# Recurrent matmuls of both LSTM layers moved from fp32 to split 16-bit operands (three bf16 weight parts, fp16 high and low state), with new scaling and handshakes

A Trainium2 kernel in raw Bass, reviewed for correctness before it was run.

## The reference

~~~python
import numpy as np
import jax
import jax.numpy as jnp
def _softmax(x, axis=-1):
    return jax.nn.softmax(x, axis=axis)
def _gelu(x):
    return jax.nn.gelu(x, approximate=True)
def _silu(x):
    return jax.nn.silu(x)
def _sigmoid(x):
    return jax.nn.sigmoid(x)
def _layernorm(x, axis=-1, eps=1e-05):
    m = jnp.mean(x, axis=axis, keepdims=True)
    v = jnp.var(x, axis=axis, keepdims=True)
    return (x - m) / jnp.sqrt(v + eps)
def _scatter_add(tgt, idx, src, axis=0):
    return tgt.at[idx].add(src)
def _segment_sum(src, seg, n):
    return jax.ops.segment_sum(src, seg, n)
kernel_name = 'mk_adaln_attn_ffn_d1_seqx_r8_466056'
def setup_inputs(seed: int=0):
    np.random.seed(seed)
    _w = jnp.asarray
    def _rec_inputs():
        import jax
        import jax.numpy as jnp
        _rk = jax.random.key(seed)
        x = -0.0003929 + 0.9999 * jax.random.normal(jax.random.fold_in(_rk, 1), (16, 128, 128), jnp.float32)
        _lenS = 128 - jax.random.randint(jax.random.fold_in(_rk, 7), (16,), 0, max(1, 128 // 4) + 1, jnp.int32)
        _lenS2 = 128 - jax.random.randint(jax.random.fold_in(_rk, 8), (16,), 0, max(1, 128 // 4) + 1, jnp.int32)
        cond_1024 = 0.00513981 + 1.0024 * jax.random.normal(jax.random.fold_in(_rk, 11), (16, 128), jnp.float32)
        return (x, cond_1024)
    x, cond_1024 = _rec_inputs()
    def _L0_cond_setup():
        import jax, jax.numpy as jnp
        import numpy as np
        D = 128
        H = 128
        key = jax.random.key(seed)
        k1, k2, k3, k4 = jax.random.split(key, 4)
        x = jax.random.normal(k1, (32, 64, D), dtype=jnp.float32)
        h0 = jax.random.normal(k2, (32, H), dtype=jnp.float32)
        Wx = jax.random.normal(k3, (D, 4 * H), dtype=jnp.float32) / jnp.sqrt(float(D))
        Wh = jax.random.normal(k4, (H, 4 * H), dtype=jnp.float32) / jnp.sqrt(float(H))
        b = jnp.zeros((4 * H,), dtype=jnp.float32)
        return {'x': x, 'h0': h0, 'Wx': Wx, 'Wh': Wh, 'b': b}
    _L0_cond_all = _L0_cond_setup()
    _L0_cond_in = {k: v for k, v in _L0_cond_all.items() if k in ('Wx', 'Wh', 'b')}
    del _L0_cond_all
    def _L0_attn_setup():
        import jax, jax.numpy as jnp
        import numpy as np
        import math
        IN_DIM = 128
        LATENT_DIM = 32
        OUT_DIM = 128
        def _kaiming(key, fan_out, fan_in):
            std = math.sqrt(2.0 / fan_in)
            return jax.random.normal(key, (fan_out, fan_in), dtype=jnp.float32) * std
        key = jax.random.key(seed)
        kx, kt, kp, kg = jax.random.split(key, 4)
        x = jax.random.normal(kx, (8, 512, IN_DIM), dtype=jnp.float32)
        W_theta = _kaiming(kt, LATENT_DIM, IN_DIM)
        W_phi = _kaiming(kp, LATENT_DIM, IN_DIM)
        W_g = _kaiming(kg, OUT_DIM, IN_DIM)
        return {'x': x, 'W_theta': W_theta, 'W_phi': W_phi, 'W_g': W_g}
    _L0_attn_all = _L0_attn_setup()
    _L0_attn_in = {k: v for k, v in _L0_attn_all.items() if k in ('W_theta', 'W_phi', 'W_g')}
    del _L0_attn_all
    def _L0_cond2_setup():
        import jax, jax.numpy as jnp
        import numpy as np
        import math
        N, T, D, H = (64, 64, 128, 128)
        key = jax.random.key(seed)
        k1, k2, k3, k4 = jax.random.split(key, 4)
        x = jax.random.normal(k1, (N, T, D), dtype=jnp.float32)
        h0 = jax.random.normal(k2, (N, H), dtype=jnp.float32)
        Wx = jax.random.normal(k3, (D, 4 * H), dtype=jnp.float32) / math.sqrt(D)
        Wh = jax.random.normal(k4, (H, 4 * H), dtype=jnp.float32) / math.sqrt(H)
        b = jnp.zeros((4 * H,), dtype=jnp.float32)
        return {'x': x, 'h0': h0, 'Wx': Wx, 'Wh': Wh, 'b': b}
    _L0_cond2_all = _L0_cond2_setup()
    _L0_cond2_in = {k: v for k, v in _L0_cond2_all.items() if k in ('Wx', 'Wh', 'b')}
    del _L0_cond2_all
    def _L0_ffn_setup():
        import jax, jax.numpy as jnp
        import numpy as np
        HIDDEN = 128
        INTER = 512
        key = jax.random.key(seed)
        k1, k2, k3, k4, k5 = jax.random.split(key, 5)
        hidden_states = jax.random.normal(k1, (4, 256, HIDDEN), dtype=jnp.float32)
        W1 = jax.random.normal(k2, (HIDDEN, INTER), dtype=jnp.float32) * (1.0 / np.sqrt(HIDDEN))
        b1 = jax.random.normal(k3, (INTER,), dtype=jnp.float32) * 0.02
        W2 = jax.random.normal(k4, (INTER, HIDDEN), dtype=jnp.float32) * (1.0 / np.sqrt(INTER))
        b2 = jax.random.normal(k5, (HIDDEN,), dtype=jnp.float32) * 0.02
        return {'hidden_states': hidden_states, 'W1': W1, 'b1': b1, 'W2': W2, 'b2': b2}
    _L0_ffn_all = _L0_ffn_setup()
    _L0_ffn_in = {k: v for k, v in _L0_ffn_all.items() if k in ('W1', 'b1', 'W2', 'b2')}
    del _L0_ffn_all
    return {'x': x, 'cond_1024': cond_1024, 'L0_cond_Wx': _L0_cond_in['Wx'], 'L0_cond_Wh': _L0_cond_in['Wh'], 'L0_cond_b': _L0_cond_in['b'], 'L0_attn_W_theta': _L0_attn_in['W_theta'], 'L0_attn_W_phi': _L0_attn_in['W_phi'], 'L0_attn_W_g': _L0_attn_in['W_g'], 'L0_cond2_Wx': _L0_cond2_in['Wx'], 'L0_cond2_Wh': _L0_cond2_in['Wh'], 'L0_cond2_b': _L0_cond2_in['b'], 'L0_ffn_W1': _L0_ffn_in['W1'], 'L0_ffn_b1': _L0_ffn_in['b1'], 'L0_ffn_W2': _L0_ffn_in['W2'], 'L0_ffn_b2': _L0_ffn_in['b2']}
def reference(x, cond_1024, L0_cond_Wx, L0_cond_Wh, L0_cond_b, L0_attn_W_theta, L0_attn_W_phi, L0_attn_W_g, L0_cond2_Wx, L0_cond2_Wh, L0_cond2_b, L0_ffn_W1, L0_ffn_b1, L0_ffn_W2, L0_ffn_b2):
    import jax
    import jax.numpy as jnp
    def _L0_cond_ref(x, h0, Wx, Wh, b):
        import jax, jax.numpy as jnp
        import numpy as np
        D = 128
        H = 128
        Hdim = h0.shape[1]
        x_proj = jnp.einsum('ntd,df->ntf', x, Wx) + b
        def step(carry, xp_t):
            prev_h, prev_c = carry
            h_bar = xp_t + prev_h @ Wh
            i = jax.nn.sigmoid(h_bar[:, 0:Hdim])
            f = jax.nn.sigmoid(h_bar[:, Hdim:2 * Hdim])
            o = jax.nn.sigmoid(h_bar[:, 2 * Hdim:3 * Hdim])
            g = jnp.tanh(h_bar[:, 3 * Hdim:4 * Hdim])
            next_c = f * prev_c + i * g
            next_h = o * jnp.tanh(next_c)
            return ((next_h, next_c), next_h)
        c0 = jnp.zeros_like(h0)
        xs = jnp.swapaxes(x_proj, 0, 1)
        _, hs = jax.lax.scan(step, (h0, c0), xs)
        return jnp.swapaxes(hs, 0, 1)
    def _L0_attn_ref(x, W_theta, W_phi, W_g):
        import jax, jax.numpy as jnp
        import numpy as np
        import math
        IN_DIM = 128
        LATENT_DIM = 32
        OUT_DIM = 128
        def _kaiming(key, fan_out, fan_in):
            std = math.sqrt(2.0 / fan_in)
            return jax.random.normal(key, (fan_out, fan_in), dtype=jnp.float32) * std
        theta_x = jnp.einsum('bnf,lf->bnl', x, W_theta)
        phi_x = jnp.einsum('bnf,lf->bnl', x, W_phi)
        fun_g_x = jnp.einsum('bnf,of->bno', x, W_g)
        scale = 1.0 / math.sqrt(IN_DIM)
        att = jnp.einsum('bnl,bml->bnm', theta_x, phi_x) * scale
        return jnp.einsum('bnm,bmo->bno', att, fun_g_x)
    def _L0_cond2_ref(x, h0, Wx, Wh, b):
        import jax, jax.numpy as jnp
        import numpy as np
        import math
        N, T, D, H = (64, 64, 128, 128)
        Hdim = h0.shape[1]
        c0 = jnp.zeros_like(h0)
        xW = jnp.einsum('ntd,dk->tnk', x, Wx) + b
        def step(carry, xw_t):
            prev_h, prev_c = carry
            a = xw_t + prev_h @ Wh
            i = jax.nn.sigmoid(a[:, :Hdim])
            f = jax.nn.sigmoid(a[:, Hdim:2 * Hdim])
            o = jax.nn.sigmoid(a[:, 2 * Hdim:3 * Hdim])
            g = jnp.tanh(a[:, 3 * Hdim:])
            next_c = f * prev_c + i * g
            next_h = o * jnp.tanh(next_c)
            return ((next_h, next_c), next_h)
        _, hs = jax.lax.scan(step, (h0, c0), xW)
        return jnp.transpose(hs, (1, 0, 2))
    def _L0_ffn_ref(hidden_states, W1, b1, W2, b2):
        import jax, jax.numpy as jnp
        import numpy as np
        HIDDEN = 128
        INTER = 512
        h = jax.nn.relu(jnp.einsum('bsh,hi->bsi', hidden_states, W1) + b1)
        return jnp.einsum('bsi,ih->bsh', h, W2) + b2
    x = x + _L0_attn_ref(_L0_cond_ref(x, cond_1024, L0_cond_Wx, L0_cond_Wh, L0_cond_b), L0_attn_W_theta, L0_attn_W_phi, L0_attn_W_g)
    x = x + _L0_ffn_ref(_L0_cond2_ref(x, cond_1024, L0_cond2_Wx, L0_cond2_Wh, L0_cond2_b), L0_ffn_W1, L0_ffn_b1, L0_ffn_W2, L0_ffn_b2)
    return x
_drawn_inputs = setup_inputs
def setup_inputs(seed=0):
    import zlib
    import numpy as np
    out = dict(_drawn_inputs(seed))
    spreads = {'L0_cond_b': (0.0, 0.1), 'L0_cond2_b': (0.0, 0.294)}
    factors = {'L0_ffn_b1': 4.233, 'L0_ffn_b2': 2.885}
    for name, (base, spread) in spreads.items():
        noise = np.random.default_rng([zlib.crc32(name.encode()), seed]).standard_normal(out[name].shape)
        drawn = base * np.exp(spread * noise) if base else spread * noise
        out[name] = jnp.asarray(drawn.astype(out[name].dtype))
    for name, factor in factors.items():
        out[name] = (out[name] * factor).astype(out[name].dtype)
    return out
~~~

## The kernel before

This version passed the check below.

~~~python
import math
from contextlib import ExitStack
import concourse.bass as bass
from concourse import mybir
def build(nc, x, cond, l1_wx, l1_wh, l1_b, w_theta, w_phi, w_g,
          l2_wx, l2_wh, l2_b, f_w1, f_b1, f_w2, f_b2, out):
    f32 = mybir.dt.float32
    ALU = mybir.AluOpType
    ACT = mybir.ActivationFunctionType
    NB, T, D = x.shape
    H = D
    LAT = w_theta.shape[0]
    P = 128
    CH = P // NB
    NCH = T // CH
    ITER = NCH // 2
    STEPS = 2 * CH
    NJ = f_w1.shape[1] // P
    FILL = 2
    GI, GF, GO, GG = range(4)
    FIG = [GG, GF, GI]
    SC_OUT = 1.0 / math.sqrt(D) / 8.0
    ctx = ExitStack()
    with ctx:
        def sb(name, shape, dt=f32):
            return ctx.enter_context(nc.sbuf_tensor(name, shape, dt))
        def ps(name):
            return ctx.enter_context(nc.psum_tensor(name, [P, 512], f32))
        def sem(name):
            return ctx.enter_context(nc.semaphore(name))
        x_rows = sb("x_rows", [P, NCH, D])
        xT = sb("xT", [P, NCH + 1, P])
        x2T = sb("x2T", [P, NCH + 1, P])
        ident = sb("ident", [P, P])
        ones = sb("ones", [P, P])
        wx = [sb(f"wx{n}", [P, 4 * H]) for n in (1, 2)]
        wh = [sb(f"wh{n}", [P, 4 * H]) for n in (1, 2)]
        bias = [sb(f"bias{n}", [P, 4 * H]) for n in (1, 2)]
        cond_rows = sb("cond_rows", [NB, H])
        h0 = sb("h0", [P, NB])
        wtp = sb("wtp", [P, 2, D])
        wg_rows = sb("wg_rows", [P, D])
        proj = sb("proj", [P, 2, D])
        w1 = sb("w1", [P, NJ * P])
        w2 = sb("w2", [P, NJ, D])
        b1 = sb("b1", [P, NJ])
        b2 = sb("b2", [P, D])
        gates = sb("gates", [P, 2, 4 * NB])
        ogate = sb("ogate", [P, NB])
        prods = sb("prods", [P, 2 * NB])
        tanhc = sb("tanhc", [P, NB])
        ring = sb("ring", [P, STEPS, NB])
        hist = sb("hist", [P, NCH, P])
        hpg = sb("hpg", [P, 2, 2, 2 * D])
        pb = sb("pb", [P, NB, D])
        xin = sb("xin", [P, 2, P])
        xres = sb("xres", [P, 2, P])
        relu = sb("relu", [P, NJ, P])
        y_sb = sb("y_sb", [P, 2, D])
        fig = [ps("fig0"), ps("fig1")]
        ob = [ps("ob0"), ps("ob1")]
        bankU, bankV, bankY, bankW = ps("bankU"), ps("bankV"), ps("bankY"), ps("bankW")
        s_id = sem("s_id")
        s_w1l = sem("s_w1l")
        s_w2l = sem("s_w2l")
        s_x0 = sem("s_x0")
        s_xr = sem("s_xr")
        s_setA = sem("s_setA")
        s_setB = sem("s_setB")
        s_scale = sem("s_scale")
        s_tr = sem("s_tr")
        quad_done = sem("quad_done")
        h0_done = sem("h0_done")
        proj_done = sem("proj_done")
        fig_ready = [sem("fig_ready1"), sem("fig_ready2")]
        o_ready = [sem("o_ready1"), sem("o_ready2")]
        gates_done = [sem("gates_done1"), sem("gates_done2")]
        tanh_done = [sem("tanh_done1"), sem("tanh_done2")]
        prod_done = [sem("prod_done1"), sem("prod_done2")]
        c_ready = [sem("c_ready1"), sem("c_ready2")]
        h_ready = [sem("h_ready1"), sem("h_ready2")]
        hist_saved = [sem("hist_saved0"), sem("hist_saved1")]
        a_mm1 = sem("a_mm1")
        a_cp1 = sem("a_cp1")
        a_mm2 = sem("a_mm2")
        a_cp2 = sem("a_cp2")
        a_mm3 = sem("a_mm3")
        x2_done = sem("x2_done")
        xin_loaded = [sem("xin_loaded0"), sem("xin_loaded1")]
        xres_loaded = [sem("xres_loaded0"), sem("xres_loaded1")]
        xp_done = sem("xp_done")
        u_ready = sem("u_ready")
        relu_done = sem("relu_done")
        y_ready = sem("y_ready")
        y_copied = sem("y_copied")
        y_stored = [sem("y_stored0"), sem("y_stored1")]
        block = ctx.enter_context(nc.Block())
        def gate_cols(g):
            return slice(g * H, (g + 1) * H)
        x_tb = x.rearrange("b (c t) d -> t b c d", t=CH)
        out_tb = out.rearrange("b (c t) d -> c t b d", t=CH)
        @block.sync
        def _(sp):
            sp.dma_start(cond_rows[:], cond).then_inc(s_x0, 16)
            for t in range(CH):
                sp.dma_start(x_rows[NB * t:NB * t + NB, :, :], x_tb[t]).then_inc(s_xr, 16)
            sp.sem_inc(hist_saved[0], 16)
            sp.sem_inc(hist_saved[1], 16)
            with sp.Fori(0, ITER) as i:
                for half in range(2):
                    sp.wait_ge(h_ready[0], i * STEPS + (CH * (half + 1) + 1))
                    sp.dma_start(hist[:, bass.ds(i * 2 + half, 1), :],
                                 ring[:, CH * half:CH * half + CH, :].rearrange("p t b -> p (t b)").unsqueeze(1)
                                 ).then_inc(hist_saved[half], 16)
            sp.wait_ge(x2_done, NB)
            sp.dma_start(xin[:, 0, :], x2T[:, 0, :]).then_inc(xin_loaded[0], 16)
            sp.wait_ge(s_setB, 2)
            sp.dma_start(xres[:, 1, :], x2T[:, NCH, :]).then_inc(xres_loaded[1], 16)
            sp.sem_inc(y_stored[0], 16)
            sp.sem_inc(y_stored[1], 32)
            def bring(i, half):
                c = i * 2 + half
                if not (isinstance(c, int) and c == 0):
                    sp.wait_ge(y_ready, c)
                sp.dma_start(xres[:, half:half + 1, :], x2T[:, bass.ds(c, 1), :]).then_inc(xres_loaded[half], 16)
                if not (isinstance(c, int) and c == 0):
                    sp.wait_ge(xp_done, c)
                sp.dma_start(xin[:, 1 - half:2 - half, :], x2T[:, bass.ds(c + 1, 1), :]).then_inc(xin_loaded[1 - half], 16)
            def store(c, slot, count):
                sp.wait_ge(y_copied, count + 1)
                sp.dma_start(out_tb[c], y_sb[:, slot, :]).then_inc(y_stored[slot], 16)
            bring(0, 0)
            bring(0, 1)
            store(0, 0, 2)
            with sp.Fori(1, ITER) as i:
                bring(i, 0)
                c1 = sp.snap(i * 2 - 1)
                sp.wait_ge(y_copied, c1 + 3)
                sp.dma_start(out_tb[bass.ds(c1, 1)].rearrange("o t b d -> (o t) b d"), y_sb[:, 1, :]).then_inc(y_stored[1], 16)
                bring(i, 1)
                c2 = sp.snap(i * 2)
                sp.wait_ge(y_copied, c2 + 3)
                sp.dma_start(out_tb[bass.ds(c2, 1)].rearrange("o t b d -> (o t) b d"), y_sb[:, 0, :]).then_inc(y_stored[0], 16)
            store(NCH - 1, 1, NCH + 1)
            for slot in range(2):
                sp.wait_ge(y_stored[slot], 16 * (NCH // 2 + 1 + slot))
        @block.gpsimd
        def _(pool):
            nc.gpsimd.memset(ident[:], 0.0).then_inc(s_id, 1)
            pool.wait_ge(s_id, 1)
            nc.gpsimd.affine_select(out=ident[:], in_=ident[:], compare_op=ALU.not_equal, fill=1.0, base=0,
                                    pattern=[[-1, P]], channel_multiplier=1).then_inc(s_id, 1)
            nc.gpsimd.memset(bias[1][:], 0.0).then_inc(s_setA, 1)
            nc.gpsimd.memset(wtp[:], 0.0).then_inc(s_setA, 1)
            pool.wait_ge(s_setA, 2)
            pool.dma_start(bias[1][0:1, :], l2_b.unsqueeze(0)).then_inc(s_w2l, 16)
            pool.dma_start(wtp[0:LAT, 0, :], w_theta).then_inc(s_w2l, 16)
            pool.dma_start(wtp[0:LAT, 1, :], w_phi).then_inc(s_w2l, 16)
            pool.dma_start(wg_rows[:], w_g).then_inc(s_w2l, 16)
            pool.dma_start(wx[1][:], l2_wx).then_inc(s_w2l, 16)
            pool.dma_start(wh[1][:], l2_wh).then_inc(s_w2l, 16)
            pool.dma_start(w1[:], f_w1).then_inc(s_w2l, 16)
            pool.dma_start(w2[:], f_w2.rearrange("(j p) d -> p j d", p=P)).then_inc(s_w2l, 16)
            pool.dma_start(b1[:], f_b1.rearrange("(j p) -> p j", p=P), allow_slow_non_contiguous=True).then_inc(s_w2l, 16)
            pool.dma_start(b2[:], f_b2.unsqueeze(0).broadcast_to([P, D])).then_inc(s_w2l, 16)
            nc.gpsimd.memset(xT[:, NCH, :], 0.0).then_inc(s_setB, 1)
            nc.gpsimd.memset(x2T[:, NCH, :], 0.0).then_inc(s_setB, 1)
            pool.wait_ge(s_w2l, 160)
            for n, src in enumerate((wx[1], wh[1], bias[1])):
                by = 0.5 if n == 1 else 1.0
                nc.gpsimd.tensor_scalar(src[:, 0:3 * H], src[:, 0:3 * H], 0.5 * by, None, ALU.mult).then_inc(s_setB, 1)
                if n == 1:
                    nc.gpsimd.tensor_scalar(src[:, 3 * H:], src[:, 3 * H:], by, None, ALU.mult).then_inc(s_setB, 1)
            nc.gpsimd.tensor_scalar(w1[:], w1[:], 0.5, None, ALU.mult).then_inc(s_setB, 1)
        SETB = 2 + 4 + 1
        @block.tensor
        def _(pe):
            def project_gate(layer, p, g, rhs):
                if g == GO:
                    dst = ob[p][:, 0:P]
                    first = True
                else:
                    k = FIG.index(g)
                    dst = fig[p][:, 0:3 * P].rearrange("p (t g b) -> p t g b", g=3, b=NB)[:, :, k, :]
                    first = k == 0
                r = rhs.rearrange("p (t b) -> p t b", b=NB) if g != GO else rhs
                o = ones[:, :].rearrange("p (t b) -> p t b", b=NB) if g != GO else ones[:, :]
                nc.tensor.matmul(dst, wx[layer][:, gate_cols(g)], r, start=first, stop=False, skip_group_check=True)
                return nc.tensor.matmul(dst, bias[layer][:, gate_cols(g)], o, start=False, stop=False,
                                        skip_group_check=True)
            def step(layer, s, count):
                p, t = s // CH, s % CH
                prev = ring[:, (s - 1) % STEPS, :]
                pe.wait_ge(h_ready[layer], count)
                for k, g in enumerate(FIG):
                    c0 = (3 * t + k) * NB
                    last = nc.tensor.matmul(fig[p][:, c0:c0 + NB], wh[layer][:, gate_cols(g)], prev,
                                            start=False, stop=True, skip_group_check=True)
                last.then_inc(fig_ready[layer], 1)
                nc.tensor.matmul(ob[p][:, NB * t:NB * t + NB], wh[layer][:, gate_cols(GO)], prev,
                                 start=False, stop=True, skip_group_check=True).then_inc(o_ready[layer], 1)
            pe.wait_ge(s_id, 2)
            pe.wait_ge(s_x0, 16)
            nc.tensor.transpose(bankW[:, 0:NB], cond_rows[:], ident[0:NB, 0:NB]).then_inc(s_tr, 1)
            pe.wait_ge(s_xr, 16 * CH)
            for q in range(NCH // 4):
                bank = (bankU, bankV)[q % 2]
                if q >= 2:
                    pe.wait_ge(quad_done, q - 1)
                for c in range(4):
                    last = nc.tensor.transpose(bank[:, c * P:c * P + P], x_rows[:, 4 * q + c, :], ident[:])
                last.then_inc(s_tr, 1)
            pe.wait_ge(quad_done, 1)
            pe.wait_ge(s_scale, 6)
            for g in FIG + [GO]:
                project_gate(0, 0, g, xT[:, 0, :])
            pe.wait_ge(quad_done, NCH // 4)
            pe.wait_ge(h0_done, 1)
            pe.wait_ge(s_setB, 1)
            with pe.Fori(0, ITER) as i:
                for s in range(STEPS):
                    p, t = s // CH, s % CH
                    step(0, s, i * STEPS + (s + 1))
                    if t < 4:
                        g = (FIG + [GO])[t]
                        rhs = xT[:, bass.ds(i * 2 + (p + 1), 1), :].rearrange("p c n -> p (c n)")
                        project_gate(0, 1 - p, g, rhs)
                    else:
                        for _ in range(FILL):
                            nc.tensor.matmul(bankW[:, 0:P], ones[:], ident[:], start=True, stop=True)
            pe.wait_ge(s_w2l, 160)
            nc.tensor.matmul(bankU[:, 0:P], wtp[:, 1, :], wtp[:, 0, :], start=True, stop=True).then_inc(s_tr, 1)
            nc.tensor.transpose(bankV[:, 0:P], wg_rows[:], ident[:]).then_inc(s_tr, 1)
            pe.wait_ge(proj_done, 2)
            for half in range(2):
                pe.wait_ge(hist_saved[half], 16 * ITER + 16)
            hist_b = hist[:].rearrange("p c (t b) -> p b (c t)", b=NB)
            mm1 = [bankU, bankV]
            for pair in range(NB // 2):
                if pair >= 2:
                    pe.wait_ge(a_cp1, pair - 1)
                for k in range(2):
                    last = nc.tensor.matmul(mm1[pair % 2][:, 256 * k:256 * k + 256], hist_b[:, 2 * pair + k, :],
                                            proj[:].rearrange("p a n -> p (a n)"), start=True, stop=True)
                last.then_inc(a_mm1, 1)
                if pair >= 1:
                    q = pair - 1
                    pe.wait_ge(a_cp1, q + 1)
                    if q >= 2:
                        pe.wait_ge(a_cp2, q - 1)
                    for k in range(2):
                        last = nc.tensor.matmul((bankY, bankW)[q % 2][:, P * k:P * k + P], hpg[:, q % 2, k, 0:D],
                                                hpg[:, q % 2, k, D:2 * D], start=True, stop=True)
                    last.then_inc(a_mm2, 1)
            q = NB // 2 - 1
            pe.wait_ge(a_cp1, q + 1)
            pe.wait_ge(a_cp2, q - 1)
            for k in range(2):
                last = nc.tensor.matmul((bankY, bankW)[q % 2][:, P * k:P * k + P], hpg[:, q % 2, k, 0:D],
                                        hpg[:, q % 2, k, D:2 * D], start=True, stop=True)
            last.then_inc(a_mm2, 1)
            for b in range(NB):
                pe.wait_ge(a_cp2, b // 2 + 1)
                if b >= 2:
                    pe.wait_ge(x2_done, b - 1)
                nc.tensor.matmul((bankU, bankV)[b % 2][:, 0:P], pb[:, b, :], hist_b[:, b, :],
                                 start=True, stop=True).then_inc(a_mm3, 1)
            pe.wait_ge(s_setB, SETB)
            pe.wait_ge(xin_loaded[0], 16)
            for g in FIG + [GO]:
                last = project_gate(1, 0, g, xin[:, 0, :])
            last.then_inc(xp_done, 1)
            def ffn_up(half, j):
                return nc.tensor.matmul((bankU, bankV)[j // 2][:, P * (j % 2):P * (j % 2) + P],
                                        w1[:, j * P:j * P + P],
                                        ring[:, CH * half:CH * half + CH, :].rearrange("p t b -> p (t b)"),
                                        start=True, stop=True)
            def ffn_down(j):
                return nc.tensor.matmul(bankY[:, 0:D], relu[:, j, :], w2[:, j, :], start=False, stop=(j == NJ - 1))
            def residual(half):
                return nc.tensor.matmul(bankY[:, 0:D], xres[:, half, :], ident[:], start=True, stop=False)
            with pe.Fori(0, ITER) as i:
                for s in range(STEPS):
                    p, t = s // CH, s % CH
                    step(1, s, i * STEPS + (s + 1))
                    c = i * 2 + p
                    if t == 0:
                        for j in range(2):
                            last = ffn_up(1 - p, j)
                        last.then_inc(u_ready, 1)
                    if t == 1:
                        for j in range(2, 4):
                            last = ffn_up(1 - p, j)
                        last.then_inc(u_ready, 1)
                    if t == 2:
                        pe.wait_ge(xres_loaded[1 - p], i * 16 + 16)
                        pe.wait_ge(y_copied, c + 1)
                        residual(1 - p)
                    if t == 3:
                        pe.wait_ge(relu_done, c * 4 + 2)
                        ffn_down(0)
                        ffn_down(1)
                    if t == 4:
                        pe.wait_ge(relu_done, c * 4 + 4)
                        ffn_down(2)
                        ffn_down(3).then_inc(y_ready, 1)
                    if t == 5:
                        pe.wait_ge(xin_loaded[1 - p], i * 16 + 16 * (p + 1))
                        project_gate(1, 1 - p, FIG[0], xin[:, 1 - p, :])
                    if t == 6:
                        project_gate(1, 1 - p, FIG[1], xin[:, 1 - p, :])
                    if t == 7:
                        project_gate(1, 1 - p, FIG[2], xin[:, 1 - p, :])
                        project_gate(1, 1 - p, GO, xin[:, 1 - p, :]).then_inc(xp_done, 1)
            pe.wait_ge(h_ready[1], T + 1)
            for j in range(4):
                last = ffn_up(1, j)
                if j % 2:
                    last.then_inc(u_ready, 1)
            pe.wait_ge(xres_loaded[1], 16 * (ITER + 1))
            pe.wait_ge(y_copied, NCH + 1)
            residual(1)
            for j in range(4):
                if j % 2 == 0:
                    pe.wait_ge(relu_done, 4 * NCH + 2 + j)
                last = ffn_down(j)
            last.then_inc(y_ready, 1)
        @block.scalar
        def _(act):
            act.dma_start(wx[0][:], l1_wx).then_inc(s_w1l, 16)
            act.dma_start(wh[0][:], l1_wh).then_inc(s_w1l, 16)
            act.wait_ge(s_scale, 1)
            act.dma_start(bias[0][0:1, :], l1_b.unsqueeze(0)).then_inc(s_w1l, 16)
            act.wait_ge(s_id, 2)
            nc.scalar.activation(tanhc[:, 0:1], ident[:, 0:1], ACT.Tanh)
            act.wait_ge(s_tr, 1)
            nc.scalar.mul(h0[:], bankW[:, 0:NB], 2.0).then_inc(h0_done, 1)
            def step(layer, s, n):
                p, t = s // CH, s % CH
                n1 = n + 1
                act.wait_ge(fig_ready[layer], n1)
                nc.scalar.activation(gates[:, s % 2, NB:4 * NB], fig[p][:, 3 * NB * t:3 * NB * (t + 1)],
                                     ACT.Tanh).then_inc(gates_done[layer], 1)
                act.wait_ge(o_ready[layer], n1)
                nc.scalar.activation(ogate[:], ob[p][:, NB * t:NB * t + NB], ACT.Tanh).then_inc(tanh_done[layer], 1)
                act.wait_ge(c_ready[layer], n1)
                nc.scalar.activation(tanhc[:], gates[:, (s + 1) % 2, 0:NB], ACT.Tanh,
                                     scale=0.5).then_inc(tanh_done[layer], 1)
            with act.Fori(0, ITER) as i:
                for s in range(STEPS):
                    step(0, s, i * STEPS + s)
            act.wait_ge(s_tr, 2 + NCH // 4)
            nc.scalar.mul(proj[:, 0, :], bankU[:, 0:P], SC_OUT).then_inc(proj_done, 1)
            act.wait_ge(s_tr, 3 + NCH // 4)
            nc.scalar.copy(proj[:, 1, :], bankV[:, 0:P]).then_inc(proj_done, 1)
            for pair in range(NB // 2):
                act.wait_ge(a_mm1, pair + 1)
                if pair >= 2:
                    act.wait_ge(a_mm2, pair - 1)
                nc.scalar.copy(hpg[:, pair % 2, :, :].rearrange("p a n -> p (a n)"),
                               (bankU, bankV)[pair % 2][:, :]).then_inc(a_cp1, 1)
            with act.Fori(0, ITER) as i:
                for s in range(STEPS):
                    step(1, s, i * STEPS + s)
        @block.vector
        def _(dve):
            nc.vector.memset(bias[0][:], 0.0).then_inc(s_scale, 1)
            nc.vector.memset(ones[:], 1.0).then_inc(s_scale, 1)
            nc.vector.memset(gates[:, 0, 0:NB], 0.0)
            dve.wait_ge(s_w1l, 48)
            for n, src in enumerate((wx[0], wh[0], bias[0])):
                by = 0.5 if n == 1 else 1.0
                nc.vector.tensor_scalar(src[:, 0:3 * H], src[:, 0:3 * H], 0.5 * by, None, ALU.mult).then_inc(s_scale, 1)
                if n == 1:
                    nc.vector.tensor_scalar(src[:, 3 * H:], src[:, 3 * H:], by, None, ALU.mult).then_inc(s_scale, 1)
            dve.wait_ge(h0_done, 1)
            nc.vector.tensor_copy(ring[:, STEPS - 1, :], h0[:]).then_inc(h_ready[0], 1)
            for q in range(NCH // 4):
                dve.wait_ge(s_tr, 2 + q)
                nc.vector.tensor_copy(xT[:, 4 * q:4 * q + 4, :].rearrange("p c n -> p (c n)"),
                                      (bankU, bankV)[q % 2][:, :]).then_inc(quad_done, 1)
            def step(layer, s, n, extra_wait=None):
                p = s % 2
                n1 = n + 1
                dve.wait_ge(gates_done[layer], n1)
                nc.vector.scalar_tensor_tensor(out=prods[:], in0=gates[:, p, 2 * NB:4 * NB], scalar=1.0,
                                               in1=gates[:, p, 0:2 * NB], op0=ALU.add,
                                               op1=ALU.mult).then_inc(prod_done[layer], 1)
                dve.wait_ge(prod_done[layer], n1)
                nc.vector.scalar_tensor_tensor(out=gates[:, 1 - p, 0:NB], in0=prods[:, 0:NB], scalar=0.5,
                                               in1=prods[:, NB:2 * NB], op0=ALU.mult,
                                               op1=ALU.add).then_inc(c_ready[layer], 1)
                if extra_wait:
                    dve.wait_ge(*extra_wait)
                dve.wait_ge(tanh_done[layer], n * 2 + 2)
                nc.vector.scalar_tensor_tensor(out=ring[:, s, :], in0=ogate[:], scalar=1.0, in1=tanhc[:],
                                               op0=ALU.add, op1=ALU.mult).then_inc(h_ready[layer], 1)
            with dve.Fori(0, ITER) as i:
                for s in range(STEPS):
                    step(0, s, i * STEPS + s, (hist_saved[s // CH], i * 16 + 16) if s % CH == 0 else None)
            dve.wait_ge(hist_saved[1], 16 * ITER + 16)
            nc.vector.tensor_copy(ring[:, STEPS - 1, :], h0[:]).then_inc(h_ready[1], 1)
            nc.vector.memset(gates[:, 0, 0:NB], 0.0)
            for pair in range(NB // 2):
                dve.wait_ge(a_mm2, pair + 1)
                nc.vector.tensor_copy(pb[:, 2 * pair:2 * pair + 2, :].rearrange("p a n -> p (a n)"),
                                      (bankY, bankW)[pair % 2][:, 0:2 * P]).then_inc(a_cp2, 1)
            xb = xT[:, 0:NCH, :].rearrange("p c (t b) -> p b (c t)", b=NB)
            x2b = x2T[:, 0:NCH, :].rearrange("p c (t b) -> p b (c t)", b=NB)
            for b in range(NB):
                dve.wait_ge(a_mm3, b + 1)
                nc.vector.tensor_tensor(out=x2b[:, b, :], in0=(bankU, bankV)[b % 2][:, 0:P], in1=xb[:, b, :],
                                        op=ALU.add).then_inc(x2_done, 1)
            dve.wait_ge(s_setB, SETB)
            dve.sem_inc(y_copied, 1)
            def relu_block(j):
                nc.vector.tensor_scalar(relu[:, j, :], (bankU, bankV)[j // 2][:, P * (j % 2):P * (j % 2) + P],
                                        b1[:, j:j + 1], 0.0, ALU.add, ALU.max).then_inc(relu_done, 1)
            with dve.Fori(0, ITER) as i:
                for s in range(STEPS):
                    p, t = s // CH, s % CH
                    step(1, s, i * STEPS + s)
                    c = i * 2 + p
                    if t == 0:
                        dve.wait_ge(u_ready, c * 2 + 1)
                        relu_block(0)
                    if t == 1:
                        relu_block(1)
                        dve.wait_ge(u_ready, c * 2 + 2)
                        relu_block(2)
                    if t == 2:
                        relu_block(3)
                    if t == 5:
                        dve.wait_ge(y_stored[1 - p], i * 16 + 16)
                        dve.wait_ge(y_ready, c + 1)
                        nc.vector.tensor_tensor(out=y_sb[:, 1 - p, :], in0=bankY[:, 0:D], in1=b2[:],
                                                op=ALU.add).then_inc(y_copied, 1)
            for j in range(4):
                if j % 2 == 0:
                    dve.wait_ge(u_ready, 2 * NCH + 1 + j // 2)
                relu_block(j)
            dve.wait_ge(y_stored[1], 16 * ITER + 16)
            dve.wait_ge(y_ready, NCH + 1)
            nc.vector.tensor_tensor(out=y_sb[:, 1, :], in0=bankY[:, 0:D], in1=b2[:], op=ALU.add).then_inc(y_copied, 1)
_INS = ['x', 'cond_1024', 'L0_cond_Wx', 'L0_cond_Wh', 'L0_cond_b', 'L0_attn_W_theta', 'L0_attn_W_phi', 'L0_attn_W_g',
        'L0_cond2_Wx', 'L0_cond2_Wh', 'L0_cond2_b', 'L0_ffn_W1', 'L0_ffn_b1', 'L0_ffn_W2', 'L0_ffn_b2']
def kernel(**inputs):
    import numpy as _np
    import concourse.bacc as _bacc
    from concourse import mybir as _mybir
    from concourse.bass_utils import run_bass_kernel_spmd as _run
    nc = _bacc.Bacc("TRN2", target_bir_lowering=False, num_devices=1)
    arrays, args = {}, []
    for name in _INS:
        a = _np.ascontiguousarray(inputs[name])
        arrays[f"in_{name}_dram"] = a
        args.append(nc.dram_tensor(f"in_{name}_dram", a.shape, _mybir.dt.from_np(a.dtype), kind="ExternalInput").ap())
    x = inputs['x']
    out = nc.dram_tensor("out_0_dram", tuple(x.shape), _mybir.dt.float32, kind="ExternalOutput").ap()
    build(nc, *args, out)
    r = _run(nc, [arrays], core_ids=[0])
    return r.results[0]["out_0_dram"]
~~~

## The change

The change takes the per-step recurrent product off the fp32 matmul path. Each scaled `wh` is split once into three bf16 parts, and each new hidden state is written as an fp16 high part plus an fp16 remainder, so the tensor engine can start on the high part while the vector engine still forms the remainder. The state is carried at 2^15 times its value to keep the fp16 remainder well in range, and `wh`, `w1` and the attention projections absorb the inverse factor. The initial state is applied once in fp32 by `initial`, so the 16-bit state can start at zero.

~~~diff
--- before.py
+++ after.py
@@ -4,8 +4,10 @@
 from concourse import mybir
 def build(nc, x, cond, l1_wx, l1_wh, l1_b, w_theta, w_phi, w_g,
           l2_wx, l2_wh, l2_b, f_w1, f_b1, f_w2, f_b2, out):
     f32 = mybir.dt.float32
+    bf16 = mybir.dt.bfloat16
+    f16 = mybir.dt.float16
     ALU = mybir.AluOpType
     ACT = mybir.ActivationFunctionType
     NB, T, D = x.shape
     H = D
@@ -18,9 +20,11 @@
     NJ = f_w1.shape[1] // P
     FILL = 2
     GI, GF, GO, GG = range(4)
     FIG = [GG, GF, GI]
-    SC_OUT = 1.0 / math.sqrt(D) / 8.0
+    HS = 2.0 ** 14
+    H_UNIT = 2.0 * HS
+    SC_OUT = 1.0 / math.sqrt(D)
     ctx = ExitStack()
     with ctx:
         def sb(name, shape, dt=f32):
             return ctx.enter_context(nc.sbuf_tensor(name, shape, dt))
@@ -37,8 +41,10 @@
         wh = [sb(f"wh{n}", [P, 4 * H]) for n in (1, 2)]
         bias = [sb(f"bias{n}", [P, 4 * H]) for n in (1, 2)]
         cond_rows = sb("cond_rows", [NB, H])
         h0 = sb("h0", [P, NB])
+        wh_parts = [sb(f"wh_parts{n}", [P, 3, 4 * H], bf16) for n in (1, 2)]
+        wh_rest = [sb(f"wh_rest{n}", [P, 4 * H]) for n in (1, 2)]
         wtp = sb("wtp", [P, 2, D])
         wg_rows = sb("wg_rows", [P, D])
         proj = sb("proj", [P, 2, D])
         w1 = sb("w1", [P, NJ * P])
@@ -46,8 +52,11 @@
         b1 = sb("b1", [P, NJ])
         b2 = sb("b2", [P, D])
         gates = sb("gates", [P, 2, 4 * NB])
         ogate = sb("ogate", [P, NB])
+        ogate1 = sb("ogate1", [P, NB])
+        h_hi = sb("h_hi", [P, STEPS, NB], f16)
+        h_lo = sb("h_lo", [P, STEPS, NB], f16)
         prods = sb("prods", [P, 2 * NB])
         tanhc = sb("tanhc", [P, NB])
         ring = sb("ring", [P, STEPS, NB])
         hist = sb("hist", [P, NCH, P])
@@ -78,8 +87,12 @@
         tanh_done = [sem("tanh_done1"), sem("tanh_done2")]
         prod_done = [sem("prod_done1"), sem("prod_done2")]
         c_ready = [sem("c_ready1"), sem("c_ready2")]
         h_ready = [sem("h_ready1"), sem("h_ready2")]
+        hi_ready = [sem("hi_ready1"), sem("hi_ready2")]
+        lo_ready = [sem("lo_ready1"), sem("lo_ready2")]
+        o1_done = [sem("o1_done1"), sem("o1_done2")]
+        s_part = [sem("s_part1"), sem("s_part2")]
         hist_saved = [sem("hist_saved0"), sem("hist_saved1")]
         a_mm1 = sem("a_mm1")
         a_cp1 = sem("a_cp1")
         a_mm2 = sem("a_mm2")
@@ -98,8 +111,21 @@
         def gate_cols(g):
             return slice(g * H, (g + 1) * H)
         x_tb = x.rearrange("b (c t) d -> t b c d", t=CH)
         out_tb = out.rearrange("b (c t) d -> c t b d", t=CH)
+        def split_wh(eng, e, layer):
+            done, w, parts, rest = s_part[layer], wh[layer], wh_parts[layer], wh_rest[layer]
+            for k in range(3):
+                src = w if k == 0 else rest
+                e.tensor_copy(parts[:, k, :], src[:]).then_inc(done, 1)
+                eng.wait_ge(done, 2 * k + 1)
+                if k < 2:
+                    e.tensor_tensor(out=rest[:], in0=src[:], in1=parts[:, k, :], op=ALU.subtract).then_inc(done, 1)
+                    eng.wait_ge(done, 2 * k + 2)
+        def start_h(layer):
+            nc.vector.memset(h_hi[:, STEPS - 1, :], 0.0).then_inc(hi_ready[layer], 1)
+            nc.vector.memset(h_lo[:, STEPS - 1, :], 0.0).then_inc(lo_ready[layer], 1)
+            nc.vector.memset(gates[:, 0, 0:NB], 0.0)
         @block.sync
         def _(sp):
             sp.dma_start(cond_rows[:], cond).then_inc(s_x0, 16)
             for t in range(CH):
@@ -107,9 +133,9 @@
             sp.sem_inc(hist_saved[0], 16)
             sp.sem_inc(hist_saved[1], 16)
             with sp.Fori(0, ITER) as i:
                 for half in range(2):
-                    sp.wait_ge(h_ready[0], i * STEPS + (CH * (half + 1) + 1))
+                    sp.wait_ge(h_ready[0], i * STEPS + CH * (half + 1))
                     sp.dma_start(hist[:, bass.ds(i * 2 + half, 1), :],
                                  ring[:, CH * half:CH * half + CH, :].rearrange("p t b -> p (t b)").unsqueeze(1)
                                  ).then_inc(hist_saved[half], 16)
             sp.wait_ge(x2_done, NB)
@@ -143,8 +169,9 @@
                 sp.dma_start(out_tb[bass.ds(c2, 1)].rearrange("o t b d -> (o t) b d"), y_sb[:, 0, :]).then_inc(y_stored[0], 16)
             store(NCH - 1, 1, NCH + 1)
             for slot in range(2):
                 sp.wait_ge(y_stored[slot], 16 * (NCH // 2 + 1 + slot))
+        SETB = 2 + 4 + 1
         @block.gpsimd
         def _(pool):
             nc.gpsimd.memset(ident[:], 0.0).then_inc(s_id, 1)
             pool.wait_ge(s_id, 1)
@@ -166,14 +193,15 @@
             nc.gpsimd.memset(xT[:, NCH, :], 0.0).then_inc(s_setB, 1)
             nc.gpsimd.memset(x2T[:, NCH, :], 0.0).then_inc(s_setB, 1)
             pool.wait_ge(s_w2l, 160)
             for n, src in enumerate((wx[1], wh[1], bias[1])):
-                by = 0.5 if n == 1 else 1.0
+                by = 1.0 / H_UNIT if n == 1 else 1.0
                 nc.gpsimd.tensor_scalar(src[:, 0:3 * H], src[:, 0:3 * H], 0.5 * by, None, ALU.mult).then_inc(s_setB, 1)
                 if n == 1:
                     nc.gpsimd.tensor_scalar(src[:, 3 * H:], src[:, 3 * H:], by, None, ALU.mult).then_inc(s_setB, 1)
-            nc.gpsimd.tensor_scalar(w1[:], w1[:], 0.5, None, ALU.mult).then_inc(s_setB, 1)
-        SETB = 2 + 4 + 1
+            nc.gpsimd.tensor_scalar(w1[:], w1[:], 1.0 / H_UNIT, None, ALU.mult).then_inc(s_setB, 1)
+            pool.wait_ge(s_setB, SETB)
+            split_wh(pool, nc.gpsimd, 1)
         @block.tensor
         def _(pe):
             def project_gate(layer, p, g, rhs):
                 if g == GO:
@@ -187,19 +215,32 @@
                 o = ones[:, :].rearrange("p (t b) -> p t b", b=NB) if g != GO else ones[:, :]
                 nc.tensor.matmul(dst, wx[layer][:, gate_cols(g)], r, start=first, stop=False, skip_group_check=True)
                 return nc.tensor.matmul(dst, bias[layer][:, gate_cols(g)], o, start=False, stop=False,
                                         skip_group_check=True)
+            def initial(layer):
+                for g in FIG + [GO]:
+                    dst = ob[0][:, 0:NB] if g == GO else fig[0][:, FIG.index(g) * NB:FIG.index(g) * NB + NB]
+                    nc.tensor.matmul(dst, wh[layer][:, gate_cols(g)], h0[:], start=False, stop=True,
+                                     skip_group_check=True)
             def step(layer, s, count):
                 p, t = s // CH, s % CH
-                prev = ring[:, (s - 1) % STEPS, :]
-                pe.wait_ge(h_ready[layer], count)
-                for k, g in enumerate(FIG):
-                    c0 = (3 * t + k) * NB
-                    last = nc.tensor.matmul(fig[p][:, c0:c0 + NB], wh[layer][:, gate_cols(g)], prev,
-                                            start=False, stop=True, skip_group_check=True)
-                last.then_inc(fig_ready[layer], 1)
-                nc.tensor.matmul(ob[p][:, NB * t:NB * t + NB], wh[layer][:, gate_cols(GO)], prev,
-                                 start=False, stop=True, skip_group_check=True).then_inc(o_ready[layer], 1)
+                def passes(h, gs):
+                    for g in gs:
+                        if g == GO:
+                            dst = ob[p][:, NB * t:NB * t + NB]
+                        else:
+                            c0 = (3 * t + FIG.index(g)) * NB
+                            dst = fig[p][:, c0:c0 + NB]
+                        for part in range(3):
+                            last = nc.tensor.matmul(dst, wh_parts[layer][:, part, gate_cols(g)],
+                                                    h[:, (s - 1) % STEPS, :],
+                                                    start=False, stop=True, skip_group_check=True)
+                    return last
+                pe.wait_ge(hi_ready[layer], count)
+                passes(h_hi, FIG + [GO])
+                pe.wait_ge(lo_ready[layer], count)
+                passes(h_lo, FIG).then_inc(fig_ready[layer], 1)
+                passes(h_lo, [GO]).then_inc(o_ready[layer], 1)
             pe.wait_ge(s_id, 2)
             pe.wait_ge(s_x0, 16)
             nc.tensor.transpose(bankW[:, 0:NB], cond_rows[:], ident[0:NB, 0:NB]).then_inc(s_tr, 1)
             pe.wait_ge(s_xr, 16 * CH)
@@ -213,10 +254,12 @@
             pe.wait_ge(quad_done, 1)
             pe.wait_ge(s_scale, 6)
             for g in FIG + [GO]:
                 project_gate(0, 0, g, xT[:, 0, :])
+            pe.wait_ge(h0_done, 1)
+            initial(0)
             pe.wait_ge(quad_done, NCH // 4)
-            pe.wait_ge(h0_done, 1)
+            pe.wait_ge(s_part[0], 5)
             pe.wait_ge(s_setB, 1)
             with pe.Fori(0, ITER) as i:
                 for s in range(STEPS):
                     p, t = s // CH, s % CH
@@ -265,12 +308,14 @@
                     pe.wait_ge(x2_done, b - 1)
                 nc.tensor.matmul((bankU, bankV)[b % 2][:, 0:P], pb[:, b, :], hist_b[:, b, :],
                                  start=True, stop=True).then_inc(a_mm3, 1)
             pe.wait_ge(s_setB, SETB)
+            pe.wait_ge(s_part[1], 5)
             pe.wait_ge(xin_loaded[0], 16)
             for g in FIG + [GO]:
                 last = project_gate(1, 0, g, xin[:, 0, :])
             last.then_inc(xp_done, 1)
+            initial(1)
             def ffn_up(half, j):
                 return nc.tensor.matmul((bankU, bankV)[j // 2][:, P * (j % 2):P * (j % 2) + P],
                                         w1[:, j * P:j * P + P],
                                         ring[:, CH * half:CH * half + CH, :].rearrange("p t b -> p (t b)"),
@@ -311,9 +356,9 @@
                         project_gate(1, 1 - p, FIG[1], xin[:, 1 - p, :])
                     if t == 7:
                         project_gate(1, 1 - p, FIG[2], xin[:, 1 - p, :])
                         project_gate(1, 1 - p, GO, xin[:, 1 - p, :]).then_inc(xp_done, 1)
-            pe.wait_ge(h_ready[1], T + 1)
+            pe.wait_ge(h_ready[1], T)
             for j in range(4):
                 last = ffn_up(1, j)
                 if j % 2:
                     last.then_inc(u_ready, 1)
@@ -333,9 +378,9 @@
             act.dma_start(bias[0][0:1, :], l1_b.unsqueeze(0)).then_inc(s_w1l, 16)
             act.wait_ge(s_id, 2)
             nc.scalar.activation(tanhc[:, 0:1], ident[:, 0:1], ACT.Tanh)
             act.wait_ge(s_tr, 1)
-            nc.scalar.mul(h0[:], bankW[:, 0:NB], 2.0).then_inc(h0_done, 1)
+            nc.scalar.mul(h0[:], bankW[:, 0:NB], H_UNIT).then_inc(h0_done, 1)
             def step(layer, s, n):
                 p, t = s // CH, s % CH
                 n1 = n + 1
                 act.wait_ge(fig_ready[layer], n1)
@@ -349,11 +394,11 @@
             with act.Fori(0, ITER) as i:
                 for s in range(STEPS):
                     step(0, s, i * STEPS + s)
             act.wait_ge(s_tr, 2 + NCH // 4)
-            nc.scalar.mul(proj[:, 0, :], bankU[:, 0:P], SC_OUT).then_inc(proj_done, 1)
+            nc.scalar.mul(proj[:, 0, :], bankU[:, 0:P], SC_OUT / H_UNIT ** 2).then_inc(proj_done, 1)
             act.wait_ge(s_tr, 3 + NCH // 4)
-            nc.scalar.copy(proj[:, 1, :], bankV[:, 0:P]).then_inc(proj_done, 1)
+            nc.scalar.mul(proj[:, 1, :], bankV[:, 0:P], 1.0 / H_UNIT).then_inc(proj_done, 1)
             for pair in range(NB // 2):
                 act.wait_ge(a_mm1, pair + 1)
                 if pair >= 2:
                     act.wait_ge(a_mm2, pair - 1)
@@ -365,17 +410,17 @@
         @block.vector
         def _(dve):
             nc.vector.memset(bias[0][:], 0.0).then_inc(s_scale, 1)
             nc.vector.memset(ones[:], 1.0).then_inc(s_scale, 1)
-            nc.vector.memset(gates[:, 0, 0:NB], 0.0)
             dve.wait_ge(s_w1l, 48)
             for n, src in enumerate((wx[0], wh[0], bias[0])):
-                by = 0.5 if n == 1 else 1.0
+                by = 1.0 / H_UNIT if n == 1 else 1.0
                 nc.vector.tensor_scalar(src[:, 0:3 * H], src[:, 0:3 * H], 0.5 * by, None, ALU.mult).then_inc(s_scale, 1)
                 if n == 1:
                     nc.vector.tensor_scalar(src[:, 3 * H:], src[:, 3 * H:], by, None, ALU.mult).then_inc(s_scale, 1)
-            dve.wait_ge(h0_done, 1)
-            nc.vector.tensor_copy(ring[:, STEPS - 1, :], h0[:]).then_inc(h_ready[0], 1)
+            dve.wait_ge(s_scale, 6)
+            split_wh(dve, nc.vector, 0)
+            start_h(0)
             for q in range(NCH // 4):
                 dve.wait_ge(s_tr, 2 + q)
                 nc.vector.tensor_copy(xT[:, 4 * q:4 * q + 4, :].rearrange("p c n -> p (c n)"),
                                       (bankU, bankV)[q % 2][:, :]).then_inc(quad_done, 1)
@@ -391,17 +436,25 @@
                                                in1=prods[:, NB:2 * NB], op0=ALU.mult,
                                                op1=ALU.add).then_inc(c_ready[layer], 1)
                 if extra_wait:
                     dve.wait_ge(*extra_wait)
+                dve.wait_ge(tanh_done[layer], n * 2 + 1)
+                nc.vector.tensor_scalar(ogate1[:], ogate[:], 1.0, HS, ALU.add, ALU.mult).then_inc(o1_done[layer], 1)
+                dve.wait_ge(o1_done[layer], n1)
                 dve.wait_ge(tanh_done[layer], n * 2 + 2)
-                nc.vector.scalar_tensor_tensor(out=ring[:, s, :], in0=ogate[:], scalar=1.0, in1=tanhc[:],
-                                               op0=ALU.add, op1=ALU.mult).then_inc(h_ready[layer], 1)
+                nc.vector.tensor_tensor(out=h_hi[:, s, :], in0=ogate1[:], in1=tanhc[:],
+                                        op=ALU.mult).then_inc(hi_ready[layer], 1)
+                nc.vector.tensor_tensor(out=ring[:, s, :], in0=ogate1[:], in1=tanhc[:],
+                                        op=ALU.mult).then_inc(h_ready[layer], 1)
+                dve.wait_ge(h_ready[layer], n1)
+                nc.vector.tensor_tensor(out=h_lo[:, s, :], in0=ring[:, s, :], in1=h_hi[:, s, :],
+                                        op=ALU.subtract).then_inc(lo_ready[layer], 1)
             with dve.Fori(0, ITER) as i:
                 for s in range(STEPS):
                     step(0, s, i * STEPS + s, (hist_saved[s // CH], i * 16 + 16) if s % CH == 0 else None)
             dve.wait_ge(hist_saved[1], 16 * ITER + 16)
-            nc.vector.tensor_copy(ring[:, STEPS - 1, :], h0[:]).then_inc(h_ready[1], 1)
-            nc.vector.memset(gates[:, 0, 0:NB], 0.0)
+            dve.wait_ge(lo_ready[0], T + 1)
+            start_h(1)
             for pair in range(NB // 2):
                 dve.wait_ge(a_mm2, pair + 1)
                 nc.vector.tensor_copy(pb[:, 2 * pair:2 * pair + 2, :].rearrange("p a n -> p (a n)"),
                                       (bankY, bankW)[pair % 2][:, 0:2 * P]).then_inc(a_cp2, 1)
~~~

## The check

The check is the build for the chip, then a run in the instruction-level simulator with its race detector on. The run must end, and the outputs must be finite and agree with the reference within bounds. The ways it can end:

A. it passes
B. a data race: two accesses to the same memory (SBUF, PSUM or DRAM) that nothing orders, a PSUM bank conflict among them
C. a semaphore race: a wait that different increments can meet, or an increment or clear that is not ordered with a wait and can change what the wait sees
D. deadlock or hang: instructions wait on each other for ever, whether the build finds the cycle, the simulator stops, or the run times out
E. NaN or inf turns up in an output or on the way
F. wrong values: finite, but they differ from the reference by more than the check allows
G. a read of memory that was never written or still holds another tile's data, or an access out of bounds
H. the build refuses the kernel: no space, an operand or instruction that the hardware rules do not allow, or a check of the builder such as low-precision accumulation
I. the chip stops the program with an error

## The review, before the run

Sizes: NB=16, CH=8, NCH=16, ITER=8, STEPS=16, T=128.

**State handshake counts.** `start_h` gives `hi_ready` and `lo_ready` one increment each, and every step adds one. Step n waits for n+1 on both, so exactly n states are finished. `h_ready` no longer has a seed increment. The dependent waits moved with it: SP uses `i * STEPS + CH * (half + 1)`, at most 128, and the tail uses `pe.wait_ge(h_ready[1], T)`. The total is 128, so no wait is unreachable or one early.

**`ring` read by `ffn_up`.** The step no longer waits on `h_ready`. It waits on `lo_ready`, and `h_lo` is issued only after `dve.wait_ge(h_ready[layer], n1)`, so `ring` is complete. The first dummy chunk in layer 2 reads slots 8..15 left from layer 1, which are written and finite.

**`h_lo` reads `h_hi` and `ring`.** There is a wait for `h_ready` but none for `hi_ready`. The `h_hi` write precedes the `ring` write on the same in-order engine, so the later completion covers it. The earlier version relied on the same rule for its `gates` memset, which has no increment.

**`ogate`, `ogate1`, `tanhc` reuse.** `tanh_done` ≥ 2n+1 covers `ogate`, 2n+2 covers `tanhc`, and `o1_done` covers `ogate1`. ACT overwrites `ogate` and `tanhc` only after PE has seen `lo_ready`, which follows both products. Rewriting `ogate1` comes after the `h_ready` wait.

**PSUM banks.** PE now starts on `hi_ready`. That increment requires the final tanh of the previous step, and ACT's `fig` and `ob` reads came before it. `fig_ready` fires after the low passes over FIG, and the remaining GO passes write a different bank. Projection still goes to `1 - p`.

**Accumulation.** The projection of GG sets `start=True` on `fig`, and GO does so on `ob`. `initial` and all six passes use `start=False` on columns already written. Repeated `stop=True` on one region is harmless on a chip, because the PSUM page of the Trainium skill says that flag has no observable effect on hardware. Group checking is skipped, as before.

**Layer switch.** `lo_ready[0]` ≥ 129 is one seed plus 128 steps, so the last `h_lo` has read `h_hi[15]` before `start_h(1)` clears it. PE last read slot 15 at step 112. The `gates` memset is ordered before layer 2 through the `a_cp2` and `x2_done` chain, and in layer 1 through `quad_done`.

**Weight split.** `s_part` runs 1 to 5 with a wait after each operation, including the in-place `rest` subtraction. DVE owns layer 0 and Pool owns layer 1, each after its scaling (`s_scale` 6, `s_setB` 7). PE waits for 5 on each. Neither splitter waits on PE, so there is no cycle. `initial(0)` also waits for `h0_done`.

**Numerics.** `ring` = (1+tanh)·2^14·tanh(c) = 2^15·h, at most 32768, below the fp16 limit of 65504. Two fp16 parts hold about 22 bits and three bf16 parts about 24. `wh` and `w1` carry 1/H_UNIT. Attention uses h three times and carries H_UNIT^-2 in `proj[:, 0]` and H_UNIT^-1 in `proj[:, 1]`. `h0` is scaled by H_UNIT against the scaled fp32 `wh`. The scaled `wh` is near 1e-6 and its third part near 1e-11, well inside the bf16 exponent range.

**Space and uninitialised reads.** SBUF use is roughly 75 KiB per partition, and eight semaphores are added. Slot 15 of `h_hi` and `h_lo` is cleared before its first read, and other slots are written before use.

**Least trusted place.** `wh_parts` is bf16 while `h_hi` and `h_lo` are fp16 in the same matmul. Nothing in the code shows the builder accepting that mix. Neither side is fp32 and output goes to fp32 PSUM, so refusal looks unlikely. Next comes the reliance on in-order completion for `h_hi`.

Chances: A 86%, B 4%, C 1%, D 2%, E 1%, F 2%, G 1%, H 3%, I 0%.

Forecast: A

## The result

The version passed the check.

## An earlier try

An earlier version of this change produced NaN or inf:

~~~text
NonfiniteError: h_hi has 80 nonfinite elements, 3.90625%
~~~

From that version to this one:

~~~diff
--- before.py
+++ after.py
@@ -121,13 +121,10 @@
                 if k < 2:
                     e.tensor_tensor(out=rest[:], in0=src[:], in1=parts[:, k, :], op=ALU.subtract).then_inc(done, 1)
                     eng.wait_ge(done, 2 * k + 2)
-        def start_h(dve, layer):
-            last = STEPS - 1
-            nc.vector.tensor_copy(h_hi[:, last, :], h0[:]).then_inc(hi_ready[layer], 1)
-            nc.vector.tensor_copy(ring[:, last, :], h0[:]).then_inc(h_ready[layer], 1)
-            dve.wait_ge(hi_ready[layer], 1)
-            nc.vector.tensor_tensor(out=h_lo[:, last, :], in0=h0[:], in1=h_hi[:, last, :],
-                                    op=ALU.subtract).then_inc(lo_ready[layer], 1)
+        def start_h(layer):
+            nc.vector.memset(h_hi[:, STEPS - 1, :], 0.0).then_inc(hi_ready[layer], 1)
+            nc.vector.memset(h_lo[:, STEPS - 1, :], 0.0).then_inc(lo_ready[layer], 1)
+            nc.vector.memset(gates[:, 0, 0:NB], 0.0)
         @block.sync
         def _(sp):
             sp.dma_start(cond_rows[:], cond).then_inc(s_x0, 16)
@@ -137,7 +134,7 @@
             sp.sem_inc(hist_saved[1], 16)
             with sp.Fori(0, ITER) as i:
                 for half in range(2):
-                    sp.wait_ge(h_ready[0], i * STEPS + (CH * (half + 1) + 1))
+                    sp.wait_ge(h_ready[0], i * STEPS + CH * (half + 1))
                     sp.dma_start(hist[:, bass.ds(i * 2 + half, 1), :],
                                  ring[:, CH * half:CH * half + CH, :].rearrange("p t b -> p (t b)").unsqueeze(1)
                                  ).then_inc(hist_saved[half], 16)
@@ -219,6 +216,11 @@
                 nc.tensor.matmul(dst, wx[layer][:, gate_cols(g)], r, start=first, stop=False, skip_group_check=True)
                 return nc.tensor.matmul(dst, bias[layer][:, gate_cols(g)], o, start=False, stop=False,
                                         skip_group_check=True)
+            def initial(layer):
+                for g in FIG + [GO]:
+                    dst = ob[0][:, 0:NB] if g == GO else fig[0][:, FIG.index(g) * NB:FIG.index(g) * NB + NB]
+                    nc.tensor.matmul(dst, wh[layer][:, gate_cols(g)], h0[:], start=False, stop=True,
+                                     skip_group_check=True)
             def step(layer, s, count):
                 p, t = s // CH, s % CH
                 def passes(h, gs):
@@ -253,9 +255,10 @@
             pe.wait_ge(s_scale, 6)
             for g in FIG + [GO]:
                 project_gate(0, 0, g, xT[:, 0, :])
+            pe.wait_ge(h0_done, 1)
+            initial(0)
             pe.wait_ge(quad_done, NCH // 4)
             pe.wait_ge(s_part[0], 5)
-            pe.wait_ge(h0_done, 1)
             pe.wait_ge(s_setB, 1)
             with pe.Fori(0, ITER) as i:
                 for s in range(STEPS):
@@ -311,6 +314,7 @@
             for g in FIG + [GO]:
                 last = project_gate(1, 0, g, xin[:, 0, :])
             last.then_inc(xp_done, 1)
+            initial(1)
             def ffn_up(half, j):
                 return nc.tensor.matmul((bankU, bankV)[j // 2][:, P * (j % 2):P * (j % 2) + P],
                                         w1[:, j * P:j * P + P],
@@ -353,7 +357,7 @@
                     if t == 7:
                         project_gate(1, 1 - p, FIG[2], xin[:, 1 - p, :])
                         project_gate(1, 1 - p, GO, xin[:, 1 - p, :]).then_inc(xp_done, 1)
-            pe.wait_ge(h_ready[1], T + 1)
+            pe.wait_ge(h_ready[1], T)
             for j in range(4):
                 last = ffn_up(1, j)
                 if j % 2:
@@ -407,7 +411,6 @@
         def _(dve):
             nc.vector.memset(bias[0][:], 0.0).then_inc(s_scale, 1)
             nc.vector.memset(ones[:], 1.0).then_inc(s_scale, 1)
-            nc.vector.memset(gates[:, 0, 0:NB], 0.0)
             dve.wait_ge(s_w1l, 48)
             for n, src in enumerate((wx[0], wh[0], bias[0])):
                 by = 1.0 / H_UNIT if n == 1 else 1.0
@@ -416,8 +419,7 @@
                     nc.vector.tensor_scalar(src[:, 3 * H:], src[:, 3 * H:], by, None, ALU.mult).then_inc(s_scale, 1)
             dve.wait_ge(s_scale, 6)
             split_wh(dve, nc.vector, 0)
-            dve.wait_ge(h0_done, 1)
-            start_h(dve, 0)
+            start_h(0)
             for q in range(NCH // 4):
                 dve.wait_ge(s_tr, 2 + q)
                 nc.vector.tensor_copy(xT[:, 4 * q:4 * q + 4, :].rearrange("p c n -> p (c n)"),
@@ -443,15 +445,15 @@
                                         op=ALU.mult).then_inc(hi_ready[layer], 1)
                 nc.vector.tensor_tensor(out=ring[:, s, :], in0=ogate1[:], in1=tanhc[:],
                                         op=ALU.mult).then_inc(h_ready[layer], 1)
-                dve.wait_ge(h_ready[layer], n1 + 1)
+                dve.wait_ge(h_ready[layer], n1)
                 nc.vector.tensor_tensor(out=h_lo[:, s, :], in0=ring[:, s, :], in1=h_hi[:, s, :],
                                         op=ALU.subtract).then_inc(lo_ready[layer], 1)
             with dve.Fori(0, ITER) as i:
                 for s in range(STEPS):
                     step(0, s, i * STEPS + s, (hist_saved[s // CH], i * 16 + 16) if s % CH == 0 else None)
             dve.wait_ge(hist_saved[1], 16 * ITER + 16)
-            start_h(dve, 1)
-            nc.vector.memset(gates[:, 0, 0:NB], 0.0)
+            dve.wait_ge(lo_ready[0], T + 1)
+            start_h(1)
             for pair in range(NB // 2):
                 dve.wait_ge(a_mm2, pair + 1)
                 nc.vector.tensor_copy(pb[:, 2 * pair:2 * pair + 2, :].rearrange("p a n -> p (a n)"),
~~~

## Which parts matter

Each of these was run through the same check:

- the change without its part at lines 191 to 273 (from `def step(layer, s, count):`) of the kernel before: deadlocked ("DeadlockException: Deadlock detected! / simulate(): machine quiescent with 26 timeline(s) still parked — deadlock: /   core 0 I-1080: parked on SemWait { wait: SyncWait { sync_type: semaphore, id: 116, ant_name: Some("gates_done1"), wait_mode: sem_ge_reg, wait_value: None, wait_reg: Some("DVE_tmp_1077") }, receive_overhead_ns: 7 }")
- the change without its part at lines 369 to 403 (from `nc.vector.memset(gates[:, 0, 0:NB], 0.0)`) of the kernel before: deadlocked ("DeadlockException: Deadlock detected! / simulate(): machine quiescent with 10 timeline(s) still parked — deadlock: /   core 0 I-1431: parked on SemWait { wait: SyncWait { sync_type: semaphore, id: 112, ant_name: Some("fig_ready1"), wait_mode: sem_ge_reg, wait_value: None, wait_reg: Some("Activation_tmp_1428") }, receive_overhead_ns: 8 }")

## Why

**The range of the fp16 state decides this change.** In a step, `ogate1` is (1 + tanh)·HS, at most 2·2^14 = 32768, and `h_hi` is that times a tanh. The magnitude stays at or below 32768, under the fp16 maximum of 65504.

The initial state has no such bound. `nc.scalar.mul(h0[:], bankW[:, 0:NB], H_UNIT)` gives 32768·cond, and `cond_1024` is roughly a unit normal. Any |cond| above about 2.0 exceeds fp16.

The earlier try did exactly that, with `nc.vector.tensor_copy(h_hi[:, last, :], h0[:])`. It ended with "h_hi has 80 nonfinite elements, 3.90625%". 80 / 0.0390625 is 2048, which is 128 × 16, one slot. About 4.6% of a unit normal lies beyond 2 in magnitude, so count and place fit the overflow.

The final version keeps `h0` in fp32. `initial` multiplies it by the fp32 `wh` into the columns of step 0, and `start_h` clears slot `STEPS - 1` of both fp16 buffers. The six passes of step 0 then add zero.

**The seed moved, so the counts had to move.**
- `start_h` gives one increment each to `hi_ready` and `lo_ready`, and every step adds one. Step n waits for n + 1.
- `h_ready` has no seed now. DVE waits for `n1`, SP for `i * STEPS + CH * (half + 1)` (at most 128), and the PE tail for `T`.

Both runs with a part left out show how closely the two sides are tied.
- **Old PE side kept.** In code order, PE's `pe.wait_ge(h_ready[layer], count)` precedes its `fig_ready` increment. DVE's `dve.wait_ge(gates_done[layer], n1)` precedes its `h_ready` increment. PE needs `h_ready[0]` ≥ 1, which now comes only from step 0 of DVE. DVE needs `gates_done1` from ACT, and ACT needs `fig_ready` from PE. The reported waiter on `gates_done1` fits.
- **Old DVE side kept.** `split_wh(dve, nc.vector, 0)` and `start_h(0)` disappear. PE's `pe.wait_ge(s_part[0], 5)` stands before its loop and nothing increments that semaphore. ACT then waits on `fig_ready1`, as the message shows.

**Reuse across steps.** `h_lo` is issued after `dve.wait_ge(h_ready[layer], n1)`. `h_ready` is raised by the `ring` product, which follows the `h_hi` product on the same engine. ACT starts its next step only after PE has seen `lo_ready`, so `ogate` and `tanhc` are no longer being read. The race detector accepted this order.

**Layer switch.** `dve.wait_ge(lo_ready[0], T + 1)` is one seed plus 128 steps. It finishes the last `h_lo` read of slot 15 before `start_h(1)` clears that slot. Dropping that wait is not run.

**Scaling.** The state is 2^15·h instead of 2·h. `wh` and `w1` carry 1/H_UNIT. Attention uses the state three times and carries `SC_OUT / H_UNIT ** 2` and `1.0 / H_UNIT`. The H_UNIT factors are powers of two, and the passing comparison confirms that they balance.

**What the evidence leaves open.** The earlier try differs in several lines at once, so no run isolates the fp16 copy of `h0`; arithmetic does. No run shows whether all three bf16 parts or the fp16 remainder are needed for the bound.

## On a chip

The pass shows that the builder and the simulator accept bf16 weights with fp16 moving data in one matmul; nothing shown measures that mix, or six accumulating passes of it, on a chip. The Trainium skill's "VectorE: DVE Perf Modes" page reports stale same-engine reads when no semaphore or intervening op separates two instructions; the code puts a wait on `h_ready`, raised by a later instruction than the `h_hi` write, before the read of `h_hi`. How that spacing behaves on silicon for these instructions is not run.

## The review in hindsight

The forecast was right. Two steps decided it.

The first was the range: "`ring` = (1+tanh)·2^14·tanh(c) = 2^15·h, at most 32768, below the fp16 limit of 65504". That is the bound the earlier try broke for the initial state. The review recorded that `h0` is scaled by H_UNIT against the fp32 `wh`. It did not work out that |cond| above about 2 would overflow fp16, which is why `initial` exists.

The second was the counting of `h_ready` without its seed: "no wait is unreachable or one early". The run that kept the old PE side deadlocks in this handshake, so the attention was well placed. The run that kept the old DVE side stops earlier, at PE's wait on `s_part[0]`, which the review counted under the weight split.

The least trusted place, bf16 against fp16 in one matmul, was left open honestly, and the build settled it.

One real but harmless flaw is the space estimate. "SBUF use is roughly 75 KiB per partition" is low; adding the listed tensors gives about 83 KiB, still far below the limit.

## What to carry to other kernels

When a state moves to fp16 with a scale, bound every value that enters the buffer, the initial state included. A bound that comes from tanh says nothing about a raw input, and the earlier try failed on exactly that.

When a seed increment moves from one semaphore to another, recount every wait on both and change every engine that raises or waits on them together. The run here that kept the old PE side deadlocked on the moved seed.
